# Three-layer compressed interaction network over 32 gathered embeddings, with dense head

A Trainium2 kernel in raw Bass, and a series of changes to it. Each change is traced through the code, then its result is given.

The kernel splits 1024 samples of 32 fields by 16 values into `NP` = 16 pairs of 1024 columns. For each pair, `pool` gathers embedding rows into one of two `gath` buffers, `sp` stores them twice into `x0_dram`, and `sp` then reloads them as `x0c`, `x_rep`, `x_rot` and the three-deep `m_rep`. Layer 0 is built from squared sums and direct products, while layers 1 and 2 multiply tiles of `m_rep` by the replicated state on the vector engine and on `pool`, and the tensor engine contracts the products with `w1_sb` and `w2_sb` in PSUM. The scalar engine applies the activations, the vector engine sums over `D`, and a small dense head runs at the end. All ordering between engines and DMAs is by hand-counted semaphores.

## The inputs

The reference program's inputs, by name, type and shape:

~~~text
dense_ctx: float32 [1024, 16]
ids: int32 [1024, 32]
tbl_0: float32 [1000, 16]
tbl_1: float32 [12500, 16]
tbl_2: float32 [125000, 16]
tbl_3: float32 [12500, 16]
tbl_4: float32 [125000, 16]
tbl_5: float32 [1250, 16]
tbl_6: float32 [1000, 16]
tbl_7: float32 [1000, 16]
tbl_8: float32 [1250, 16]
tbl_9: float32 [125000, 16]
tbl_10: float32 [1000, 16]
tbl_11: float32 [12500, 16]
tbl_12: float32 [125000, 16]
tbl_13: float32 [125000, 16]
tbl_14: float32 [1000, 16]
tbl_15: float32 [1250, 16]
tbl_16: float32 [125000, 16]
tbl_17: float32 [12500, 16]
tbl_18: float32 [125000, 16]
tbl_19: float32 [12500, 16]
tbl_20: float32 [1000, 16]
tbl_21: float32 [12500, 16]
tbl_22: float32 [125000, 16]
tbl_23: float32 [125000, 16]
tbl_24: float32 [125000, 16]
tbl_25: float32 [1000, 16]
tbl_26: float32 [125000, 16]
tbl_27: float32 [1000, 16]
tbl_28: float32 [1250, 16]
tbl_29: float32 [1000, 16]
tbl_30: float32 [125000, 16]
tbl_31: float32 [12500, 16]
W_top1: float32 [208, 512]
b_top1: float32 [512]
W_top2: float32 [512, 256]
b_top2: float32 [256]
W_top3: float32 [256, 1]
L0_rec_W0: float32 [32, 32, 64]
L0_rec_W1: float32 [32, 64, 64]
L0_rec_W2: float32 [32, 64, 64]
~~~

## The kernel

This version passes the check below.

~~~python
from contextlib import ExitStack
import concourse.bass as bass
from concourse import mybir
F32 = mybir.dt.float32
I32 = mybir.dt.int32
U32 = mybir.dt.uint32
ALU = mybir.AluOpType
RELU = mybir.ActivationFunctionType.Relu
SQUARE = mybir.ActivationFunctionType.Square
AX_X = mybir.AxisListType.X
B, M, D = 1024, 32, 16
K = 64
Q = 4
CHUNK = 512
PAIR = 2 * CHUNK
NP = B * D // PAIR
BP = PAIR // D
BC = CHUNK // D
GPP = BP // Q
T = M // Q
ST = 4
XT = 2
QB = 2
RING = 4
POOL_RING = 2
M_BUFS = 3
POOL_FROM = 3
F1, F2 = 512, 256
NCTX = 16
SLOTS = [(1, 0)]
for _p in range(1, NP):
    SLOTS += [(1, _p), (2, _p - 1)]
SLOTS += [(2, NP - 1)]
NS = len(SLOTS)
SLOT_OF = {s: i for i, s in enumerate(SLOTS)}
def v0_units(i):
    return 3 if i >= POOL_FROM else 4
UNIT_BASE = [0]
for _i in range(NS):
    UNIT_BASE.append(UNIT_BASE[-1] + v0_units(_i) + 4)
SUMS_AT = [(3, 5), (4, 6)] + [(0, 3)] * NS
POOL_SEQ = [("x", 2)]
for _i in range(POOL_FROM, NS):
    POOL_SEQ.append(("u", _i))
    if SLOTS[_i][0] == 1 and SLOTS[_i][1] + 1 < NP:
        POOL_SEQ.append(("x", SLOTS[_i][1] + 1))
POOL_AT = {s: i for i, s in enumerate(POOL_SEQ)}
def build(nc, ids, limits, tables, wa, wb, wd, sel, selt, w1, w2, wt1, bt1, wt2, bt2, wt3, dense, out):
    ctx = ExitStack()
    with ctx:
        def sb(name, shape, dt=F32):
            return ctx.enter_context(nc.sbuf_tensor(name, shape, dt))
        def pb(name, shape):
            return ctx.enter_context(nc.psum_tensor(name, shape, F32))
        def sem(name):
            return ctx.enter_context(nc.semaphore(name))
        x0_dram = nc.dram_tensor("x0_scratch", [NP, 2 * M, PAIR], F32).ap()
        ids_sb = sb("ids_sb", [128, NP * GPP], I32)
        lim_sb = sb("lim_sb", [128, 2])
        rows_sb = sb("rows_sb", [128, NP * GPP], U32)
        gath = [sb(f"gath{i}", [128, GPP, D]) for i in range(2)]
        x0c = [sb(f"x0c{i}", [2 * M, CHUNK]) for i in range(2)]
        x_rep = sb("x_rep", [128, PAIR])
        x_rot = sb("x_rot", [128, XT, PAIR])
        xsq = sb("xsq", [2 * M, CHUNK])
        sums_sq = sb("sums_sq", [128, QB, PAIR])
        m_rep = sb("m_rep", [128, M_BUFS * T, PAIR])
        wa_sb = sb("wa_sb", [128, ST, K])
        wb_sb = sb("wb_sb", [128, ST, K])
        w0_sb = sb("w0_sb", [128, ST, K])
        wd_sb = sb("wd_sb", [2 * M, K])
        wdiag_sb = sb("wdiag_sb", [2 * M, K])
        sel_sb = sb("sel_sb", [2 * M, QB, 128])
        selt_sb = sb("selt_sb", [128, QB, 2 * M])
        w_sb = [None, sb("w1_sb", [128, 2, T, K]), sb("w2_sb", [128, 2, T, K])]
        b1_sb = sb("b1_sb", [128, F1 // 128])
        b2_sb = sb("b2_sb", [128, F2 // 128])
        wt3_sb = sb("wt3_sb", [128, F2 // 128])
        state = [sb(f"state{l}", [128, CHUNK]) for l in range(3)]
        z_sb = [sb(f"z{l}_sb", [128, NP, BC]) for l in range(3)]
        xb = [sb(f"xb{i}", [128, PAIR]) for i in range(2)]
        prod = sb("prod", [128, RING, 2, PAIR])
        prod_pool = sb("prod_pool", [128, POOL_RING, 2, PAIR])
        spare = (NP - 3) % M_BUFS * T
        z01 = m_rep[:, spare, :]
        z2c = m_rep[0:K + NCTX, spare + 1, :]
        wt2_sb = m_rep[:, spare + 2, :].rearrange("p (c f) -> p c f", f=F2)
        wt1a = m_rep[:, spare + 3, 0:F1]
        wt1b = m_rep[0:K + NCTX, spare + 3, F1:2 * F1]
        h1 = prod[:, 0:2, :, :].rearrange("p a b c -> p (a b) c")
        h2 = prod[:, 2, :, :]
        y_sb = prod[0:1, 3, 0, :]
        rep = [pb(f"rep{v}", [128, PAIR]) for v in range(2)]
        acc1 = pb("acc1", [128, CHUNK])
        acc2 = pb("acc2", [128, CHUNK])
        pair_sum = pb("pair_sum", [128, PAIR])
        acc0 = pair_sum[:, 0:CHUNK]
        acc_of = [acc0, acc1, acc2]
        top = [rep[0][:, 0:CHUNK], rep[0][:, CHUNK:PAIR], rep[1][:, 0:CHUNK], rep[1][:, CHUNK:PAIR]]
        ids_in = sem("ids_in")
        w0_in = sem("w0_in")
        w1_in = sem("w1_in")
        w2_in = sem("w2_in")
        top_in = sem("top_in")
        rows_ready = sem("rows_ready")
        w0_summed = sem("w0_summed")
        w0_ready = sem("w0_ready")
        diag_summed = sem("diag_summed")
        diag_ready = sem("diag_ready")
        gathered = [sem(f"gathered{i}") for i in range(2)]
        x0_stored = sem("x0_stored")
        x0c_in = [sem(f"x0c_in{i}") for i in range(2)]
        x_in = sem("x_in")
        m_in = [[sem(f"m_in{i}_{j}") for j in range(T // 2)] for i in range(M_BUFS)]
        sums_ready = sem("sums_ready")
        sq_ready = sem("sq_ready")
        sq_used = sem("sq_used")
        xsq_ready = sem("xsq_ready")
        first_x = sem("first_x")
        first_rep = sem("first_rep")
        l0_done = sem("l0_done")
        rep0_ready = sem("rep0_ready")
        rep1_ready = sem("rep1_ready")
        xb_ready = sem("xb_ready")
        unit_ready = sem("unit_ready")
        unit_used = sem("unit_used")
        pool_ready = sem("pool_ready")
        pool_used = sem("pool_used")
        state_ready = [sem(f"state_ready{l}") for l in range(3)]
        z_ready = [sem(f"z_ready{l}") for l in range(3)]
        z_in = [sem(f"z_in{i}") for i in range(2)]
        top_ready = sem("top_ready")
        top_read = sem("top_read")
        y_ready = sem("y_ready")
        out_done = sem("out_done")
        def after(eng, s, count):
            if count > 0:
                eng.wait_ge(s, count)
        def m_tiles(p, t, n):
            first = p % M_BUFS * T + t
            return m_rep[:, first:first + n, :]
        def m_loaded(eng, p, j):
            eng.wait_ge(m_in[p % M_BUFS][j], 16 * Q * (p // M_BUFS + 1))
        def x_multiplied(eng, p):
            if p < 2:
                eng.wait_ge(first_x, p + 1)
            else:
                eng.wait_ge(pool_ready, POOL_AT[("x", p)] + 1)
        def slot_read(eng, i):
            eng.wait_ge(unit_ready, UNIT_BASE[i + 1])
            if i >= POOL_FROM:
                eng.wait_ge(pool_ready, POOL_AT[("u", i)] + 1)
        block = ctx.enter_context(nc.Block())
        @block.sync
        def _(sp):
            sp.dma_start(ids_sb[:, :], ids).then_inc(ids_in, 16)
            sp.dma_start(lim_sb[:, :], limits).then_inc(ids_in, 16)
            for p in range(NP):
                sp.wait_ge(gathered[p % 2], 16 * GPP * (p // 2 + 1))
                dst = x0_dram[p].rearrange("(again m) c -> again (m c)", again=2).rearrange("again (r c) -> r again c", c=PAIR // Q)
                src = gath[p % 2][:, :, :].rearrange("r g d -> r (g d)")
                sp.dma_start(dst, src[:, None, :].to_broadcast([128, 2, PAIR // Q])).then_inc(x0_stored, 16)
                sp.wait_ge(x0_stored, 16 * (p + 1))
                after(sp, l0_done, p - 1)
                for a in range(2):
                    sp.dma_start(x0c[p % 2][M * a:M * a + M, :],
                                 x0_dram[p, 0:M, CHUNK * a:CHUNK * a + CHUNK]).then_inc(x0c_in[p % 2], 16)
                if p > 0:
                    x_multiplied(sp, p - 1)
                rows = x0_dram[p, 0:1, :]
                src = bass.AP(rows.tensor, rows.offset, [[PAIR, M], [0, Q], [1, PAIR]])
                sp.dma_start(x_rep[:, :], src).then_inc(x_in, 16)
                for t in range(XT):
                    rows = x0_dram[p, 1 + Q * t:2 + Q * t, :]
                    src = bass.AP(rows.tensor, rows.offset, [[PAIR, M], [PAIR, Q], [1, PAIR]])
                    sp.dma_start(x_rot[:, t, :], src).then_inc(x_in, 16)
                if p >= M_BUFS:
                    slot_read(sp, SLOT_OF[(2, p - M_BUFS)])
                for j in range(T // 2):
                    for q in range(Q):
                        m = T * q + 2 * j
                        rows = x0_dram[p, m:m + 1, :]
                        src = bass.AP(rows.tensor, rows.offset, [[0, M], [1, 2 * PAIR]])
                        dst = m_tiles(p, 2 * j, 2)[M * q:M * q + M]
                        sp.dma_start(dst, src).then_inc(m_in[p % M_BUFS][j], 16)
            slot_read(sp, SLOT_OF[(2, NP - 3)])
            for src, dst in ((wt1[0:2 * K, :], wt1a), (wt1[2 * K:3 * K + NCTX, :], wt1b), (wt2, wt2_sb), (wt3, wt3_sb[:, :]),
                             (bt1, b1_sb[:, :]), (bt2, b2_sb[:, :]), (dense, z2c[K:K + NCTX, :])):
                sp.dma_start(dst, src).then_inc(top_in, 16)
            for half in range(2):
                ps = slice(NP // 2 * half, NP // 2 * half + NP // 2)
                for l, dst in ((0, z01[0:K, :]), (1, z01[K:2 * K, :]), (2, z2c[0:K, :])):
                    sp.wait_ge(z_ready[l], ps.stop)
                    v = dst.rearrange("k (p a b) -> k p a b", a=2, b=BC)
                    for a in range(2):
                        sp.dma_start(v[:, ps, a, :], z_sb[l][K * a:K * a + K, ps, :]).then_inc(z_in[half], 16)
            sp.wait_ge(y_ready, Q)
            sp.dma_start(out.rearrange("b one -> one b"), y_sb).then_inc(out_done, 16)
            sp.wait_ge(out_done, 16)
        @block.gpsimd
        def _(pool):
            def gather(first, count):
                for n in range(first, min(first + count, NP * GPP)):
                    p, g = n // GPP, n % GPP
                    if g == 0:
                        after(pool, x0_stored, 16 * (p - 1))
                    pool.indirect_dma_start(
                        out=gath[p % 2][:, g, :], out_offset=None, in_=tables,
                        in_offset=bass.IndirectOffsetOnAxis(ap=rows_sb[:, n:n + 1], axis=0),
                    ).then_inc(gathered[p % 2], 16)
            def product(at, in0, in1):
                if at < POOL_RING:
                    pool.wait_ge(l0_done, at + 1)
                else:
                    pool.wait_ge(pool_used, at - POOL_RING + 1)
                nc.gpsimd.tensor_tensor(prod_pool[:, at % POOL_RING], in0, in1[:, None, :].to_broadcast([128, 2, PAIR]),
                                        ALU.mult).then_inc(pool_ready, 1)
            def layer0_product(p):
                pool.wait_ge(x_in, 16 * (1 + XT) * (p + 1))
                product(POOL_AT[("x", p)], x_rot[:, :, :], x_rep)
            def unit(i):
                l, p = SLOTS[i]
                m_loaded(pool, p, T // 2 - 1)
                pool.wait_ge(xb_ready, i - POOL_FROM + 1)
                product(POOL_AT[("u", i)], m_tiles(p, T - 2, 2), xb[i % 2])
            pool.wait_ge(rows_ready, 1)
            gather(0, 56)
            layer0_product(2)
            gather(56, 16)
            ahead = 72
            for i in range(POOL_FROM, NS):
                l, p = SLOTS[i]
                if l == 1:
                    unit(i)
                    gather(ahead, 4)
                    if p + 1 < NP:
                        layer0_product(p + 1)
                    gather(ahead + 4, 2)
                    ahead += 6
                else:
                    gather(ahead, 5)
                    unit(i)
                    gather(ahead + 5, 5)
                    ahead += 10
        @block.vector
        def _(dve):
            dve.wait_ge(ids_in, 32)
            nc.vector.tensor_scalar(rows_sb[:, :], ids_sb[:, :], lim_sb[:, 0:1], lim_sb[:, 1:2],
                                    ALU.min, ALU.add).then_inc(rows_ready, 1)
            dve.wait_ge(w0_in, 5 * 16)
            nc.vector.tensor_tensor(w0_sb[:, 0:XT, :], wa_sb[:, 0:XT, :], wb_sb[:, 0:XT, :], ALU.add)
            nc.vector.tensor_tensor(wa_sb[:, XT:ST, :], wa_sb[:, XT:ST, :], wb_sb[:, XT:ST, :], ALU.add).then_inc(w0_summed, 1)
            dve.wait_ge(w0_summed, 1)
            nc.vector.tensor_scalar(w0_sb[:, XT:ST, :], wa_sb[:, XT:ST, :], 0.5, None, ALU.mult).then_inc(w0_ready, 1)
            dve.wait_ge(diag_summed, 1)
            nc.vector.tensor_tensor(wdiag_sb[:, :], wd_sb[:, :], acc1[0:2 * M, 0:K], ALU.subtract).then_inc(diag_ready, 1)
            def first_layer0(p):
                dve.wait_ge(x_in, 16 * (1 + XT) * (p + 1))
                nc.vector.tensor_tensor(prod_pool[:, p], x_rot[:, :, :], x_rep[:, None, :].to_broadcast([128, XT, PAIR]),
                                        ALU.mult).then_inc(first_x, 1)
            def unit(number, in0, in1):
                after(dve, unit_used, number - RING + 1)
                nc.vector.tensor_tensor(prod[:, number % RING], in0, in1[:, None, :].to_broadcast([128, 2, PAIR]),
                                        ALU.mult).then_inc(unit_ready, 1)
            def sum_d(l, p):
                dve.wait_ge(state_ready[l], p + 1)
                nc.vector.tensor_reduce(out=z_sb[l][:, p, :], in_=state[l][:, :].rearrange("k (b d) -> k b d", d=D),
                                        op=ALU.add, axis=AX_X).then_inc(z_ready[l], 1)
            first_layer0(0)
            dve.wait_ge(state_ready[0], 1)
            for v in range(2):
                for q in range(Q):
                    last = nc.vector.tensor_copy(rep[v][M * q:M * q + M, CHUNK:PAIR], state[0][K + M * v:K + M * v + M, :])
                last.then_inc(first_rep, 1)
            for i, (l, p) in enumerate(SLOTS):
                base, nv = UNIT_BASE[i], v0_units(i)
                if i >= POOL_FROM:
                    dve.wait_ge(xb_ready, i - POOL_FROM + 1)
                else:
                    dve.wait_ge(rep0_ready, i + 1)
                if i == 0:
                    dve.wait_ge(first_rep, 1)
                for u in range(nv):
                    m_loaded(dve, p, u)
                    unit(base + u, m_tiles(p, 2 * u, 2), rep[0])
                    if u == 1 and l == 1 and p < 2:
                        sum_d(0, p)
                    if u == 1 and l == 1 and p > 0:
                        sum_d(1, p - 1)
                dve.wait_ge(rep1_ready, i + 1)
                if i == 0:
                    dve.wait_ge(first_rep, 2)
                for u in range(T // 2):
                    m_loaded(dve, p, u)
                    unit(base + nv + u, m_tiles(p, 2 * u, 2), rep[1])
                    if i == 0 and u == 0:
                        first_layer0(1)
                    if u == 0 and l == 2 and p + 2 < NP:
                        sum_d(0, p + 2)
                    if u == 1 and l == 2 and p > 0:
                        sum_d(2, p - 1)
                    if u == 1 and i == NS - 1:
                        sum_d(1, NP - 1)
            sum_d(2, NP - 1)
            dve.wait_ge(top_ready, 2 * (F1 + F2) // 128 + 1)
            for j in range(2, Q):
                nc.vector.tensor_copy(y_sb[:, B // Q * j:B // Q * j + B // Q],
                                      top[0][M * j:M * j + 1, 0:B // Q]).then_inc(y_ready, 1)
        @block.scalar
        def _(act):
            for src, dst, signal in ((wa, wa_sb[:, :, :], w0_in), (wb, wb_sb[:, :, :], w0_in), (wd, wd_sb[:, :], w0_in),
                                     (selt, selt_sb[:, :, :], w0_in), (sel, sel_sb[:, :, :], w0_in),
                                     (w1, w_sb[1][:, :, :, :], w1_in), (w2, w_sb[2][:, :, :, :], w2_in)):
                act.dma_start(dst, src).then_inc(signal, 16)
            def relu_state(l, p):
                after(act, z_ready[l], p)
                if l < 2 and p > 0:
                    act.wait_ge(rep1_ready, SLOT_OF[(l + 1, p - 1)] + 1)
                nc.scalar.activation(state[l][:, :], acc_of[l][:, :], RELU).then_inc(state_ready[l], 1)
            def relu_slot(i):
                act.wait_ge(unit_used, UNIT_BASE[i + 1])
                if i >= POOL_FROM:
                    act.wait_ge(pool_used, POOL_AT[("u", i)] + 1)
                relu_state(*SLOTS[i])
            def relu0(p):
                act.wait_ge(l0_done, p + 1)
                relu_state(0, p)
            def square_x(p):
                act.wait_ge(x0c_in[p % 2], 32 * (p // 2 + 1))
                after(act, l0_done, p)
                nc.scalar.activation(xsq[:, :], x0c[p % 2][:, :], SQUARE).then_inc(xsq_ready, 1)
            def square(p, t):
                act.wait_ge(sums_ready, QB * p + t + 1)
                after(act, sq_used, p)
                nc.scalar.activation(sums_sq[:, t, :], pair_sum[:, :], SQUARE).then_inc(sq_ready, 1)
            def replicate(i, v, chunks=2):
                l, p = SLOTS[i]
                act.wait_ge(state_ready[l - 1], p + 1)
                for a in range(chunks):
                    for q in range(Q):
                        last = nc.scalar.copy(rep[v][M * q:M * q + M, CHUNK * a:CHUNK * a + CHUNK],
                                              state[l - 1][K * a + M * v:K * a + M * v + M, :])
                last.then_inc(rep1_ready if v else rep0_ready, 1)
            def copy_xb(i):
                if i < POOL_FROM:
                    return
                act.wait_ge(rep0_ready, i + 1)
                if i - 2 >= POOL_FROM:
                    act.wait_ge(pool_ready, POOL_AT[("u", i - 2)] + 1)
                nc.scalar.copy(xb[i % 2][:, :], rep[0][:, :]).then_inc(xb_ready, 1)
            square_x(0)
            square(0, 0)
            square(0, 1)
            relu0(0)
            replicate(0, 0, 1)
            replicate(0, 1, 1)
            for i, (l, p) in enumerate(SLOTS):
                nxt = p + 1 if l == 1 and p + 1 < NP else None
                if i > 0:
                    act.wait_ge(unit_ready, UNIT_BASE[i])
                    replicate(i, 1)
                if i == 0:
                    square_x(1)
                    square(1, 0)
                    square(1, 1)
                    relu0(1)
                elif i > 1 and nxt is not None:
                    square_x(nxt)
                    square(nxt, 0)
                if l == 2 and p + 2 < NP:
                    relu0(p + 2)
                at_once = 0 < i < NS - 1 and SLOTS[i + 1] == (2, SLOTS[i - 1][1])
                if at_once:
                    relu_slot(i - 1)
                if i + 1 < NS:
                    act.wait_ge(unit_ready, UNIT_BASE[i] + v0_units(i))
                    replicate(i + 1, 0)
                    copy_xb(i + 1)
                if i == 1:
                    square_x(nxt)
                    square(nxt, 0)
                    square(nxt, 1)
                elif i > 1 and nxt is not None:
                    square(nxt, 1)
                if i > 0 and not at_once:
                    relu_slot(i - 1)
            relu_slot(NS - 1)
            act.wait_ge(top_in, 7 * 16)
            g = 0
            for half in range(2):
                for mt in range(F1 // 128):
                    act.wait_ge(top_ready, g + 1)
                    nc.scalar.activation(h1[:, mt, CHUNK * half:CHUNK * half + CHUNK], top[g % 4], RELU,
                                         bias=b1_sb[:, mt:mt + 1]).then_inc(top_read, 1)
                    g += 1
            for half in range(2):
                for mt in range(F2 // 128):
                    act.wait_ge(top_ready, g + 1)
                    nc.scalar.activation(h2[:, mt, CHUNK * half:CHUNK * half + CHUNK], top[g % 4], RELU,
                                         bias=b2_sb[:, mt:mt + 1]).then_inc(top_read, 1)
                    g += 1
            act.wait_ge(top_ready, g + 1)
            for j in range(2):
                nc.scalar.copy(y_sb[:, B // Q * j:B // Q * j + B // Q],
                               top[0][M * j:M * j + 1, 0:B // Q]).then_inc(y_ready, 1)
        @block.tensor
        def _(pe):
            def pair_sums(p, t):
                n = QB * p + t
                pe.wait_ge(x0c_in[p % 2], 32 * (p // 2 + 1))
                if t == 0:
                    after(pe, state_ready[0], p)
                else:
                    pe.wait_ge(sq_ready, n)
                for a in range(2):
                    last = nc.tensor.matmul(pair_sum[:, CHUNK * a:CHUNK * a + CHUNK], sel_sb[M * a:M * a + M, t, :],
                                            x0c[p % 2][M * a:M * a + M, :], start=True, stop=True)
                last.then_inc(sums_ready, 1)
            def layer0(p):
                pe.wait_ge(sq_ready, QB * p + QB)
                for t in range(QB):
                    for a in range(2):
                        last = nc.tensor.matmul(acc0[K * a:K * a + K, :], w0_sb[:, XT + t, :],
                                                sums_sq[:, t, CHUNK * a:CHUNK * a + CHUNK], start=t == 0, stop=False)
                last.then_inc(sq_used, 1)
                x_multiplied(pe, p)
                at = p if p < 2 else POOL_AT[("x", p)] % POOL_RING
                for t in range(XT):
                    for a in range(2):
                        last = nc.tensor.matmul(acc0[K * a:K * a + K, :], w0_sb[:, t, :],
                                                prod_pool[:, at, t, CHUNK * a:CHUNK * a + CHUNK], start=False, stop=False)
                if p >= 2:
                    last.then_inc(pool_used, 1)
                pe.wait_ge(xsq_ready, p + 1)
                for a in range(2):
                    last = nc.tensor.matmul(acc0[K * a:K * a + K, :], wdiag_sb[M * a:M * a + M, :],
                                            xsq[M * a:M * a + M, :], start=False, stop=True)
                last.then_inc(l0_done, 1)
            def unit(acc, src, ws, start, stop, used):
                for k, w in enumerate(ws):
                    for a in range(2):
                        last = nc.tensor.matmul(acc[K * a:K * a + K, :], w, src[:, k, CHUNK * a:CHUNK * a + CHUNK],
                                                start=start and k == 0, stop=stop and k == 1)
                last.then_inc(used, 1)
            pe.wait_ge(w0_ready, 1)
            for t in range(QB):
                last = nc.tensor.matmul(acc1[0:2 * M, 0:K], selt_sb[:, t, :], w0_sb[:, XT + t, :], start=t == 0, stop=t == QB - 1)
            last.then_inc(diag_summed, 1)
            pair_sums(0, 0)
            pair_sums(0, 1)
            pe.wait_ge(diag_ready, 1)
            layer0(0)
            pe.wait_ge(w1_in, 16)
            pe.wait_ge(w2_in, 16)
            for i, (l, p) in enumerate(SLOTS):
                base, nv = UNIT_BASE[i], v0_units(i)
                acc, w = acc_of[l], w_sb[l]
                pooled = i >= POOL_FROM
                after(pe, state_ready[l], p)
                for n in range(nv + 4):
                    pe.wait_ge(unit_ready, base + n + 1)
                    v, u = (0, n) if n < nv else (1, n - nv)
                    unit(acc, prod[:, (base + n) % RING], [w[:, v, 2 * u + k, :] for k in range(2)],
                         n == 0, not pooled and n == nv + 3, unit_used)
                    if l == 1 and p + 1 < NP and n in SUMS_AT[i]:
                        pair_sums(p + 1, SUMS_AT[i].index(n))
                    if i == 0 and n == 6:
                        layer0(1)
                if pooled:
                    at = POOL_AT[("u", i)]
                    pe.wait_ge(pool_ready, at + 1)
                    unit(acc, prod_pool[:, at % POOL_RING], [w[:, 0, T - 2 + k, :] for k in range(2)], False, True, pool_used)
                if i > 0 and l == 1 and p + 1 < NP:
                    layer0(p + 1)
            pe.wait_ge(top_in, 7 * 16)
            g = 0
            for half in range(2):
                pe.wait_ge(z_in[half], 6 * 16)
                cols = slice(CHUNK * half, CHUNK * half + CHUNK)
                for mt in range(F1 // 128):
                    f = slice(128 * mt, 128 * mt + 128)
                    after(pe, top_read, g - 3)
                    nc.tensor.matmul(top[g % 4], wt1a[:, f], z01[:, cols], start=True, stop=False)
                    nc.tensor.matmul(top[g % 4], wt1b[:, f], z2c[:, cols], start=False, stop=True).then_inc(top_ready, 1)
                    g += 1
            for half in range(2):
                cols = slice(CHUNK * half, CHUNK * half + CHUNK)
                for mt in range(F2 // 128):
                    pe.wait_ge(top_read, max(g - 3, (half + 1) * (F1 // 128)))
                    for kt in range(F1 // 128):
                        last = nc.tensor.matmul(top[g % 4], wt2_sb[:, kt, 128 * mt:128 * mt + 128], h1[:, kt, cols],
                                                start=kt == 0, stop=kt == F1 // 128 - 1)
                    last.then_inc(top_ready, 1)
                    g += 1
            pe.wait_ge(top_read, g)
            for kt in range(F2 // 128):
                for j in range(Q):
                    last = nc.tensor.matmul(top[0][M * j:M * j + 1, 0:B // Q], wt3_sb[:, kt:kt + 1],
                                            h2[:, kt, B // Q * j:B // Q * j + B // Q],
                                            start=kt == 0, stop=kt == F2 // 128 - 1)
            last.then_inc(top_ready, 1)
def kernel(**inputs):
    import numpy as np
    import concourse.bacc as bacc
    from concourse.bass_utils import run_bass_kernel_spmd
    nc = bacc.Bacc("TRN2", target_bir_lowering=False, num_devices=1)
    tbls = [np.asarray(inputs[f"tbl_{f}"]) for f in range(M)]
    sizes = np.array([t.shape[0] for t in tbls])
    firsts = np.concatenate([[0], np.cumsum(sizes)[:-1]])
    w0 = np.asarray(inputs["L0_rec_W0"])
    k = np.arange(1, M // 2 + 1).reshape(ST, 1, Q) + np.zeros((1, M, 1), int)
    m = np.arange(M).reshape(1, M, 1) + np.zeros((ST, 1, Q), int)
    pm, ph = m.ravel(), (m + k).ravel() % M
    twice = (k.ravel() < M // 2).astype(np.float32)[:, None]
    def by_pair(a):
        return a.reshape(ST, 128, K).transpose(1, 0, 2)
    sel = np.zeros((M, ST * 128), np.float32)
    sel[pm, np.arange(ST * 128)] = 1
    sel[ph, np.arange(ST * 128)] = 1
    sel = sel.reshape(M, ST, 128)[:, XT:]
    def by_tile(w):
        return np.asarray(w).reshape(Q, T, 2, M, K).transpose(0, 3, 2, 1, 4).reshape(128, 2, T, K)
    def by_column(v, n):
        return np.asarray(v).reshape(n, 128).T
    ids = np.asarray(inputs["ids"]).reshape(NP, Q, GPP, M).transpose(3, 1, 0, 2).reshape(128, -1)
    args = {
        "ids": ids,
        "limits": np.repeat(np.stack([sizes - 1, firsts], 1).astype(np.float32), Q, axis=0),
        "tables": np.concatenate(tbls, axis=0),
        "wa": by_pair(w0[pm, ph]),
        "wb": by_pair(np.where(twice, w0[ph, pm], np.zeros_like(w0[ph, pm]))),
        "wd": np.tile(w0[np.arange(M), np.arange(M)], (2, 1)),
        "sel": np.tile(sel, (2, 1, 1)),
        "selt": np.tile(sel.transpose(2, 1, 0), (1, 1, 2)),
        "w1": by_tile(inputs["L0_rec_W1"]),
        "w2": by_tile(inputs["L0_rec_W2"]),
        "wt1": np.asarray(inputs["W_top1"]),
        "bt1": by_column(inputs["b_top1"], F1 // 128),
        "wt2": np.asarray(inputs["W_top2"]).reshape(F1 // 128, 128, F2).transpose(1, 0, 2),
        "bt2": by_column(inputs["b_top2"], F2 // 128),
        "wt3": by_column(inputs["W_top3"], F2 // 128),
        "dense": np.asarray(inputs["dense_ctx"]).T,
    }
    arrays, aps = {}, []
    for name, a in args.items():
        a = np.ascontiguousarray(a)
        arrays[f"in_{name}"] = a
        aps.append(nc.dram_tensor(f"in_{name}", a.shape, mybir.dt.from_np(a.dtype), kind="ExternalInput").ap())
    aps.append(nc.dram_tensor("out_y", (B, 1), F32, kind="ExternalOutput").ap())
    build(nc, *aps)
    r = run_bass_kernel_spmd(nc, [arrays], core_ids=[0])
    return r.results[0]["out_y"]
~~~

## The check

Each version is built for the chip and then run in the instruction-level simulator with its race detector on. The run must end, and the outputs must be finite and agree with the reference within bounds. A version can fail by a data race (a PSUM bank conflict among them), a semaphore race, a deadlock, NaN or inf, wrong values, a read of memory that it has not written, or a refusal by the build. The simulator fills memory that was never written with NaN and refuses most reads of bytes that still belong to an earlier tile.

## Change 1, to the kernel above

~~~diff
--- before.py
+++ after.py
@@ -178,9 +178,9 @@
                     slot_read(sp, SLOT_OF[(2, p - M_BUFS)])
                 for j in range(T // 2):
                     for q in range(Q):
-                        m = T * q + 2 * j
+                        m = Q * 2 * j + q
                         rows = x0_dram[p, m:m + 1, :]
-                        src = bass.AP(rows.tensor, rows.offset, [[0, M], [1, 2 * PAIR]])
+                        src = bass.AP(rows.tensor, rows.offset, [[0, M], [Q * PAIR, 2], [1, PAIR]])
                         dst = m_tiles(p, 2 * j, 2)[M * q:M * q + M]
                         sp.dma_start(dst, src).then_inc(m_in[p % M_BUFS][j], 16)
             slot_read(sp, SLOT_OF[(2, NP - 3)])
~~~

The change has each load into `m_rep` fetch two rows of `x0_dram` that lie `Q` rows apart, starting at `Q * 2 * j + q`, where it fetched two adjacent rows. Two things are to be checked: whether the source pattern stays inside the rows written for pair `p`, and whether the row held by each tile and partition block of `m_rep` matches the weight row that `by_tile` places there.

`x0_dram[p]` has 2 * 32 = 64 rows, and the store before `sp.wait_ge(x0_stored, 16 * (p + 1))` writes them all. The first row fetched, `Q * 2 * j + q`, is at most 24 + 3 = 27, and the second lies 4 further, at most 31. The source stays inside rows that were written.

The destination is tiles 2j and 2j + 1 in partitions 32q to 32q + 31, so block q of tile t now holds row 4t + q. `by_tile` splits the row axis as `(Q, T)` and moves q to the partitions and t to the tiles, so the weight at that place belongs to row 8q + t. The two agree only where 3t = 7q, which is q = 0, t = 0 and q = 3, t = 7: two of 32 places.

At q = 0, t = 1 the products of row 4 meet the weights of row 1. `unit` on the tensor engine sums such terms into `acc1` and `acc2`. No count changes and all data is finite, so the kernel ends with wrong values.

Verdict: it gives wrong values.

Result: the version gave wrong values.

~~~text
output 0 (1024, 1): relative error 4.910e-01 (under 2e-2 is asked for); farthest at (543, 0): 36.879024505615234 for 6.409341812133789
~~~

## Change 2, to the kernel above

~~~diff
--- before.py
+++ after.py
@@ -25,6 +25,7 @@
 POOL_RING = 2
 M_BUFS = 3
 POOL_FROM = 3
+HG = GPP // 2
 F1, F2 = 512, 256
 NCTX = 16
 SLOTS = [(1, 0)]
@@ -107,7 +108,7 @@
         w0_ready = sem("w0_ready")
         diag_summed = sem("diag_summed")
         diag_ready = sem("diag_ready")
-        gathered = [sem(f"gathered{i}") for i in range(2)]
+        gathered = [[sem(f"gathered{i}_{h}") for h in range(2)] for i in range(2)]
         x0_stored = sem("x0_stored")
         x0c_in = [sem(f"x0c_in{i}") for i in range(2)]
         x_in = sem("x_in")
@@ -139,6 +140,8 @@
         def m_tiles(p, t, n):
             first = p % M_BUFS * T + t
             return m_rep[:, first:first + n, :]
+        def half_landed(eng, p, h):
+            eng.wait_ge(gathered[p % 2][h], 16 * HG * (p // 2 + 1))
         def m_loaded(eng, p, j):
             eng.wait_ge(m_in[p % M_BUFS][j], 16 * Q * (p // M_BUFS + 1))
         def x_multiplied(eng, p):
@@ -156,7 +159,8 @@
             sp.dma_start(ids_sb[:, :], ids).then_inc(ids_in, 16)
             sp.dma_start(lim_sb[:, :], limits).then_inc(ids_in, 16)
             for p in range(NP):
-                sp.wait_ge(gathered[p % 2], 16 * GPP * (p // 2 + 1))
+                for h in range(2):
+                    half_landed(sp, p, h)
                 dst = x0_dram[p].rearrange("(again m) c -> again (m c)", again=2).rearrange("again (r c) -> r again c", c=PAIR // Q)
                 src = gath[p % 2][:, :, :].rearrange("r g d -> r (g d)")
                 sp.dma_start(dst, src[:, None, :].to_broadcast([128, 2, PAIR // Q])).then_inc(x0_stored, 16)
@@ -204,10 +208,14 @@
                     p, g = n // GPP, n % GPP
                     if g == 0:
                         after(pool, x0_stored, 16 * (p - 1))
+                    if g == 0 or g == HG:
+                        h = n // HG - 2
+                        if h >= 0:
+                            half_landed(pool, h // 2, h % 2)
                     pool.indirect_dma_start(
                         out=gath[p % 2][:, g, :], out_offset=None, in_=tables,
                         in_offset=bass.IndirectOffsetOnAxis(ap=rows_sb[:, n:n + 1], axis=0),
-                    ).then_inc(gathered[p % 2], 16)
+                    ).then_inc(gathered[p % 2][g // HG], 16)
             def product(at, in0, in1):
                 if at < POOL_RING:
                     pool.wait_ge(l0_done, at + 1)
~~~

The change splits each `gathered` semaphore into one per half of `GPP` gathers, and makes `gather` wait for the half issued two halves earlier. Two things are to be checked: whether each count in `half_landed` equals all the increments issued so far to that `gathered[p % 2][h]`, and whether the waits of `pool` and `sp` can always be met without a cycle through `x0_stored`.

`HG` is 8, so each `gathered[p % 2][h]` receives 8 * 16 = 128 increments per pair of its parity, and `half_landed` asks for 128 * (p // 2 + 1), the sum through pair `p`. When `pool` waits in pair `p`, the half belongs to pair `p - 1`, fully issued, and pair `p + 1` comes later on the same queue. When `sp` waits for pair `p`, pair `p + 2` is held at `g == 0` until `x0_stored` reaches 16 * (p + 1), by a store issued after that wait. Each count equals everything issued.

The Trainium skill's DMA page says DMA engines do not wait on semaphores, so the halves `pool` awaits land without `sp`. At pair `p`, `x0_stored` needs the store of pair `p - 2`, whose gathers are issued. Before that store, `sp` waits for product `("x", p - 4)` and the units of slot `(2, p - 6)`, as far as `pool` makes them. From pair 5 on, `pool` reaches this gather in slot `(2, p - 4)`, after its share of both; earlier pairs need neither from `pool`. The `x0_stored` wait itself is unchanged from the kernel that passes, so no circle closes.

Verdict: it passes the check.

Result: the version passed the check.

## Change 3, on top of change 2

~~~diff
--- before.py
+++ after.py
@@ -182,9 +182,9 @@
                     slot_read(sp, SLOT_OF[(2, p - M_BUFS)])
                 for j in range(T // 2):
                     for q in range(Q):
-                        m = T * q + 2 * j
+                        m = Q * 2 * j + q
                         rows = x0_dram[p, m:m + 1, :]
-                        src = bass.AP(rows.tensor, rows.offset, [[0, M], [1, 2 * PAIR]])
+                        src = bass.AP(rows.tensor, rows.offset, [[0, M], [Q * PAIR, 2], [1, PAIR]])
                         dst = m_tiles(p, 2 * j, 2)[M * q:M * q + M]
                         sp.dma_start(dst, src).then_inc(m_in[p % M_BUFS][j], 16)
             slot_read(sp, SLOT_OF[(2, NP - 3)])
@@ -208,10 +208,6 @@
                     p, g = n // GPP, n % GPP
                     if g == 0:
                         after(pool, x0_stored, 16 * (p - 1))
-                    if g == 0 or g == HG:
-                        h = n // HG - 2
-                        if h >= 0:
-                            half_landed(pool, h // 2, h % 2)
                     pool.indirect_dma_start(
                         out=gath[p % 2][:, g, :], out_offset=None, in_=tables,
                         in_offset=bass.IndirectOffsetOnAxis(ap=rows_sb[:, n:n + 1], axis=0),
@@ -527,7 +523,7 @@
     sel[ph, np.arange(ST * 128)] = 1
     sel = sel.reshape(M, ST, 128)[:, XT:]
     def by_tile(w):
-        return np.asarray(w).reshape(Q, T, 2, M, K).transpose(0, 3, 2, 1, 4).reshape(128, 2, T, K)
+        return np.asarray(w).reshape(T, Q, 2, M, K).transpose(1, 3, 2, 0, 4).reshape(128, 2, T, K)
     def by_column(v, n):
         return np.asarray(v).reshape(n, 128).T
     ids = np.asarray(inputs["ids"]).reshape(NP, Q, GPP, M).transpose(3, 1, 0, 2).reshape(128, -1)
~~~

The change loads rows `Q` apart into `m_rep`, reorders `by_tile`, and removes the `half_landed` wait from `gather`. Two things are to be checked: whether `by_tile` and the `m_rep` loads assign the same row to each tile and partition block, and whether the `x0_stored` wait alone keeps increments for pair `p` off `gathered[p % 2][h]` until `sp` has finished waiting for pair `p - 2`.

With `m = Q * 2 * j + q`, a load puts rows 8j + q and 8j + q + 4 into tiles 2j and 2j + 1, partitions 32q to 32q + 31. Block q of tile t holds row 4t + q, at most 31, within the 64 rows stored per pair. `by_tile` splits the row axis as `(T, Q)`, so row 4t + q sits at [t, q], and `transpose(1, 3, 2, 0, 4)` orders the axes as q, state, half, tile, `K`. Partition block q and tile t name the same row on both sides, including tiles 6 and 7 used by `pool`.

At `g == 0` of pair `p`, ahead of all 16 gathers, `pool` waits for `x0_stored` >= 16 * (p - 1). `sp` adds 16 per pair with one store outstanding, so the store of pair `p - 2` has landed. `sp` issued it after both `half_landed` waits for that pair, whose 128 * ((p - 2) // 2 + 1) is the sum of all increments issued until then. Pairs 0 and 1 use separate semaphores. No increment arrives early.

Verdict: it passes the check.

Result: the version passed the check.

## Change 4, on top of change 2

~~~diff
--- before.py
+++ after.py
@@ -527,7 +527,7 @@
     sel[ph, np.arange(ST * 128)] = 1
     sel = sel.reshape(M, ST, 128)[:, XT:]
     def by_tile(w):
-        return np.asarray(w).reshape(Q, T, 2, M, K).transpose(0, 3, 2, 1, 4).reshape(128, 2, T, K)
+        return np.asarray(w).reshape(T, Q, 2, M, K).transpose(1, 3, 2, 0, 4).reshape(128, 2, T, K)
     def by_column(v, n):
         return np.asarray(v).reshape(n, 128).T
     ids = np.asarray(inputs["ids"]).reshape(NP, Q, GPP, M).transpose(3, 1, 0, 2).reshape(128, -1)
~~~

The change makes `by_tile` split the first row index of `w1` and `w2` as `T` by `Q` instead of `Q` by `T`, with a matching transpose. Two things are to be checked: whether the transposed axes still give the partition, half, tile and `K` order that `w_sb` is read in, and whether the row at each tile and partition block agrees with the row loaded into `m_rep`.

The new reshape gives axes `(T, Q, 2, M, K)`, and `transpose(1, 3, 2, 0, 4)` turns them into (q, state, half, tile, `K`). The final `reshape(128, 2, T, K)` therefore still has 32q + state as partition. `rep[v]` holds state 32v + s in partition 32q + s, and `w[:, v, 2 * u + k, :]` picks half v and the tile, so the axis order and the states agree.

The row now placed at block q, tile t is 4t + q. The loads in `sp` use `m = T * q + 2 * j` and two adjacent rows, so `m_rep` holds row 8q + t there. The two are equal only where 3t = 7q, which is q = 0, t = 0 and q = 3, t = 7.

At the other thirty places the field and the weight differ: at q = 1, t = 0, products of row 8 are contracted with the weights of row 1. `unit` accumulates these into `acc1` and `acc2` for every pair. Nothing is unwritten and no wait changes, so the run ends with finite but wrong values.

Verdict: it gives wrong values.

Result: the version gave wrong values.

~~~text
output 0 (1024, 1): relative error 5.077e-01 (under 2e-2 is asked for); farthest at (554, 0): -1.1327381134033203 for 32.341590881347656
~~~

## Change 5, to the kernel above

~~~diff
--- before.py
+++ after.py
@@ -157,10 +157,11 @@
             sp.dma_start(lim_sb[:, :], limits).then_inc(ids_in, 16)
             for p in range(NP):
                 sp.wait_ge(gathered[p % 2], 16 * GPP * (p // 2 + 1))
-                dst = x0_dram[p].rearrange("(again m) c -> again (m c)", again=2).rearrange("again (r c) -> r again c", c=PAIR // Q)
-                src = gath[p % 2][:, :, :].rearrange("r g d -> r (g d)")
-                sp.dma_start(dst, src[:, None, :].to_broadcast([128, 2, PAIR // Q])).then_inc(x0_stored, 16)
-                sp.wait_ge(x0_stored, 16 * (p + 1))
+                for again in range(2):
+                    row = x0_dram[p, M * again:M * again + 1, :]
+                    dst = bass.AP(row.tensor, row.offset, [[PAIR // Q, Q], [PAIR, M], [1, PAIR // Q]])
+                    sp.dma_start(dst, gath[p % 2][:, :, :].rearrange("r g d -> r (g d)")).then_inc(x0_stored, 16)
+                sp.wait_ge(x0_stored, 32 * (p + 1))
                 after(sp, l0_done, p - 1)
                 for a in range(2):
                     sp.dma_start(x0c[p % 2][M * a:M * a + M, :],
@@ -203,7 +204,7 @@
                 for n in range(first, min(first + count, NP * GPP)):
                     p, g = n // GPP, n % GPP
                     if g == 0:
-                        after(pool, x0_stored, 16 * (p - 1))
+                        after(pool, x0_stored, 32 * (p - 1))
                     pool.indirect_dma_start(
                         out=gath[p % 2][:, g, :], out_offset=None, in_=tables,
                         in_offset=bass.IndirectOffsetOnAxis(ap=rows_sb[:, n:n + 1], axis=0),
~~~

The change replaces the broadcast store of `gath` into `x0_dram` by two stores, one per copy, with a hand-built destination pattern and doubled `x0_stored` counts. Two things are to be checked: whether every wait on `x0_stored` names the count at which both stores of the pair have landed, and whether the destination pattern walks fields and quarters in the order of the partitions of `gath`.

Each pair now has two stores of 16 increments, 32 in all. `sp.wait_ge(x0_stored, 32 * (p + 1))` names the sum of everything issued through pair `p`. The wait in `gather`, `32 * (p - 1)`, names both stores of pair `p - 2`, and the stores of pair `p - 1` are issued only after `sp` has seen that count. The counts hold.

`ids` is transposed to fields, then quarters, so partition r of `gath` holds field r // 4, quarter r % 4, as one run of 256 values. The destination pattern `[[PAIR // Q, Q], [PAIR, M], [1, PAIR // Q]]` has the quarter outermost, so run r goes to row r % 32, quarter r // 32. Partition 1, which is field 0, quarter 1, lands in row 1, columns 0 to 255, the place of field 1's first 16 samples.

For field m and quarter q the place is right only where 3m = 31q, which is two of 128 runs. `x0c`, `x_rep`, `x_rot` and `m_rep` are all loaded from these rows, so all layers mix fields and samples and give wrong values.

Verdict: it gives wrong values.

Result: the version gave wrong values.

~~~text
output 0 (1024, 1): relative error 5.027e-01 (under 2e-2 is asked for); farthest at (445, 0): 42.001590728759766 for 11.188735961914062
~~~
